# A change to a kernel

A Trainium2 kernel in raw Bass. Each change is traced through the code before it is run; then its result is given, and at the end why.

## The inputs

From the reference program:

~~~python
kernel_name = 'mk_sandwich_d1_jaxref_r4_d1c13b'
_drawn_inputs = setup_inputs
def setup_inputs(seed: int=0):
    np.random.seed(seed)
    _w = jnp.asarray
    def _L0_attn_setup():
        import jax, jax.numpy as jnp
        import numpy as np
        EMBED_DIM = 512
        NUM_HEADS = 16
        HEAD_DIM = EMBED_DIM // NUM_HEADS
        WINDOW = 128
        THETA = 10000.0
        def _rope_cos_sin(seq_len, dim, dtype):
            inv_freq = 1.0 / THETA ** (jnp.arange(0, dim, 2, dtype=jnp.float32) / dim)
            t = jnp.arange(seq_len, dtype=jnp.float32)
            angles = t[:, None] * inv_freq[None, :]
            angles = jnp.repeat(angles, 2, axis=-1)
            return (jnp.cos(angles).astype(dtype), jnp.sin(angles).astype(dtype))
        def _rotate_half(x):
            x2 = x.reshape(*x.shape[:-1], x.shape[-1] // 2, 2)
            rot = jnp.stack([-x2[..., 1], x2[..., 0]], axis=-1)
            return rot.reshape(x.shape)
        key = jax.random.key(seed)
        k1, k2, k3, k4 = jax.random.split(key, 4)
        x = jax.random.normal(k1, (2, 512, EMBED_DIM), dtype=jnp.float32)
        scale = 1.0 / np.sqrt(EMBED_DIM)
        W_qkv = jax.random.normal(k2, (EMBED_DIM, 3 * EMBED_DIM), dtype=jnp.float32) * scale
        W_out = jax.random.normal(k3, (EMBED_DIM, EMBED_DIM), dtype=jnp.float32) * scale
        b_out = jax.random.normal(k4, (EMBED_DIM,), dtype=jnp.float32) * 0.01
        return {'x': x, 'W_qkv': W_qkv, 'W_out': W_out, 'b_out': b_out}
    _L0_attn_in = _L0_attn_setup()
    def _L0_ffn_setup():
        import jax, jax.numpy as jnp
        import numpy as np
        D_MODEL = 512
        D_EXPERT = 2048
        EPS = 1e-08
        def ternary_quant(w):
            scale = jnp.mean(jnp.abs(w)) + EPS
            q = jnp.clip(jnp.round(w / scale), -1.0, 1.0) * scale
            return w + jax.lax.stop_gradient(q - w)
        key = jax.random.key(seed)
        k_x, k_up, k_gate, k_down = jax.random.split(key, 4)
        std_in = 1.0 / np.sqrt(D_MODEL)
        std_exp = 1.0 / np.sqrt(D_EXPERT)
        return {'x': jax.random.normal(k_x, (4, 512, D_MODEL), dtype=jnp.float32), 'W_up': jax.random.normal(k_up, (D_EXPERT, D_MODEL), dtype=jnp.float32) * std_in, 'W_gate': jax.random.normal(k_gate, (D_EXPERT, D_MODEL), dtype=jnp.float32) * std_in, 'W_down': jax.random.normal(k_down, (D_MODEL, D_EXPERT), dtype=jnp.float32) * std_exp}
    _L0_ffn_in = _L0_ffn_setup()
    _d = {'L0_attn_x': _L0_attn_in['x'], 'L0_attn_W_qkv': _L0_attn_in['W_qkv'], 'L0_attn_W_out': _L0_attn_in['W_out'], 'L0_attn_b_out': _L0_attn_in['b_out'], 'L0_ffn_W_up': _L0_ffn_in['W_up'], 'L0_ffn_W_gate': _L0_ffn_in['W_gate'], 'L0_ffn_W_down': _L0_ffn_in['W_down']}
    _x0 = _d['L0_attn_x']
    _d['L0_attn_x'] = jax.random.normal(jax.random.fold_in(jax.random.key(seed), 1), (2, 2048, 512), dtype=_x0.dtype)
    del _x0
    return _d
def setup_inputs(seed=0):
    import zlib
    import numpy as np
    out = dict(_drawn_inputs(seed))
    spreads = {}
    factors = {}
    for name, (base, spread) in spreads.items():
        noise = np.random.default_rng([zlib.crc32(name.encode()), seed]).standard_normal(out[name].shape)
        drawn = base * np.exp(spread * noise) if base else spread * noise
        out[name] = jnp.asarray(drawn.astype(out[name].dtype))
    for name, factor in factors.items():
        out[name] = (out[name] * factor).astype(out[name].dtype)
    return out
~~~

## The kernel

This version passes the check below. Parts that the changes do not touch are left out, as marked.

~~~python
from contextlib import ExitStack
import numpy as np
import concourse.bass as bass
from concourse import mybir
P = 128
F32 = mybir.dt.float32
F16 = mybir.dt.float16
F8 = mybir.dt.float8e4
I32 = mybir.dt.int32
ALU = mybir.AluOpType
ACT = mybir.ActivationFunctionType
AX = mybir.AxisListType
D = 512
H = 16
HD = D // H
WINDOW = P
F = 2048
BATCH, SEQ = 2, 2048
TOK = BATCH * SEQ
MT = 512
NM = TOK // MT
TT = MT // P
DC = D // P
FC = F // P
NG = H // 4
STEPS = TT * 2
UNITS = NG * STEPS
ALL_UNITS = NM * UNITS
VALUES = HD + 1
PER_BATCH = SEQ // MT
EPS = 1e-5
QKV_SCALE = 32.0
P_SCALE = 2.0 ** 14
XN_SCALE = 2.0 ** 10
H_SCALE = 2.0 ** -3
NEG = -1.0e38
LAG = 3
LEAD = 2
BY_PE = LEAD * UNITS
PROBS, PARTS, TURNED = 4, 2, 4
HT = 2
HALVES = 2 * NM
PAIRS = FC // 2
ALL_PAIRS = HALVES * PAIRS
HELD = 4
DOWN_LAG = 2
FF_FIRST = LEAD * UNITS
TAIL = ALL_UNITS + LAG + 2
END = FF_FIRST + 2 * (ALL_PAIRS + DOWN_LAG) + 8
CHUNK = 512
CHUNKS = D * F // P // CHUNK
PIECE = 2 * CHUNK
PIECES = D * F // P // PIECE
FILLER = [
    [("Q", 2, (0, 1))],
    [("Q", 2, (2, 3))],
    [("K", 2, (0, 1))],
    [("K", 2, (2, 3))],
    [("V", 1, (0, 1))],
    [("V", 1, (2, 3)), ("OT", 3, ())],
    [("Y", 0, (0, 1))],
    [("Y", 0, (2, 3))],
    [("Y", 1, (0, 1))],
    [("Y", 1, (2, 3))],
    [("V", 2, (0, 1))],
    [("V", 2, (2, 3))],
    [("Q", 3, (0, 1))],
    [("Q", 3, (2, 3)), ("K", 3, (0,))],
    [("K", 3, (1, 2))],
    [("K", 3, (3,)), ("Y", 2, (0,))],
    [("Y", 2, (1, 2))],
    [("Y", 2, (3,)), ("V", 3, (0,))],
    [("V", 3, (1, 2))],
    [("V", 3, (3,)), ("T", 0, ()), ("T", 1, ())],
    [("T", 2, ()), ("T", 3, ()), ("Q", 0, (0, 1))],
    [("Q", 0, (2, 3))],
    [("K", 0, (0, 1))],
    [("K", 0, (2, 3))],
    [("Y", 3, (0, 1))],
    [("Y", 3, (2, 3))],
    [("Q", 1, (0, 1))],
    [("Q", 1, (2, 3))],
    [("K", 1, (0, 1))],
    [("K", 1, (2, 3)), ("OT", 0, ())],
    [("OT", 1, ()), ("OT", 2, ()), ("V", 0, (0,))],
    [("V", 0, (1, 2, 3))],
]
BEFORE = ([("T", t) for t in range(TT)]
          + [("Q", 0), ("K", 0), ("V", 0), ("Q", 1), ("K", 1)])
SUM_SLOTS = {12: 0, 22: 1, 32: 2}
def tile_of(kind, idx, i):
    if kind == "Y" or (kind, idx) == ("OT", 3):
        return i - 1
    if kind == "T" or kind == "V" and idx == 0 or kind in ("Q", "K") and idx <= 1:
        return i + 1
    return i
def pieces_at(s):
    i, u = divmod(s, UNITS)
    if i > NM:
        return []
    pieces = [(kind, idx, tile_of(kind, idx, i), chunks) for kind, idx, chunks in FILLER[u]]
    sums = [("M", SUM_SLOTS[s], 0, ())] if s in SUM_SLOTS else []
    return sums + [p for p in pieces if 0 <= p[2] < NM and not (i == 0 and (p[2] < 0 or p[:3] in PREPARED))]
PREPARED = [(kind, idx, 0) for kind, idx in BEFORE]
JOBS = list(PREPARED)
ENDS = [[] for _ in range(END)]
STARTS = [[] for _ in range(END)]
for _s in range(END):
    for _p in pieces_at(_s):
        if _p[:3] not in JOBS:
            JOBS.append(_p[:3])
            STARTS[_s].append(_p[:3])
        if _p[3] in ((), ) or _p[3][-1] == TT - 1:
            ENDS[_s].append(_p[:3])
NUMBER = {job: n for n, job in enumerate(JOBS)}
assert [j for e in ENDS for j in e] == JOBS[len(BEFORE):]
ENDED = {job: s for s, e in enumerate(ENDS) for job in e}
def last_with_three_banks():
    return max(n for n, job in enumerate(JOBS) if job in PREPARED or ENDED[job] <= FF_FIRST - 6)
THREE = last_with_three_banks()
BANK, PRIOR = [], []
for _n in range(len(JOBS)):
    BANK.append(_n % 3 if _n <= THREE else [b for b in (0, 1) if b != (BANK[-1] if BANK[-1] < 2 else BANK[-2])][0])
    PRIOR.append(max((m for m in range(_n) if BANK[m] == BANK[_n]), default=None))
def ff_first_slot(half):
    return FF_FIRST + 2 * PAIRS * half
def ff_jobs_at(s):
    jobs = []
    for half in range(HALVES):
        for t in range(HT):
            if s == ff_first_slot(half) - HT + t:
                jobs.append(("FT", half * HT + t))
    q, odd = divmod(s - FF_FIRST, 2)
    if 0 <= q < ALL_PAIRS:
        jobs.append(("G" if odd else "U", q))
    return jobs
FF_JOBS, FF_BANK, FF_PRIOR = [], [], []
for _s in range(END):
    for _job in ff_jobs_at(_s):
        _n = len(FF_JOBS)
        FF_JOBS.append(_job)
        if _s < TAIL:
            FF_BANK.append(2)
        else:
            FF_BANK.append([3, 4, 2][_n % 3])
        FF_PRIOR.append(max((m for m in range(_n) if FF_BANK[m] == FF_BANK[_n]), default=None))
FF_NUMBER = {job: n for n, job in enumerate(FF_JOBS)}
def at_least(engine, semaphore, value):
    if value > 0:
        engine.wait_ge(semaphore, value)
def high_units(s):
    if s < BY_PE:
        return [s - 1] if s else []
    return ([s - 1] if s == BY_PE else []) + ([s] if s < ALL_UNITS else [])
def layer(nc, x, w_qkv, w_out, b_out, w_up, w_gate, w_down, cos_t, sin_t, bands, ident_in, out):
    with ExitStack() as ctx:
        def sb(name, shape, dt=F32):
            return ctx.enter_context(nc.sbuf_tensor(name, shape, dt))
        def ps(name):
            return ctx.enter_context(nc.psum_tensor(name, [P, 512], F32))
        def sem(name):
            return ctx.enter_context(nc.semaphore(name))
        def sems(name, count):
            return [sem(f"{name}{k}") for k in range(count)]
        W = sb("W", [P, 3, DC, D])
        Wo = sb("Wo", [P, DC, D])
        ternary = [sb("up_q", [P, DC, F], F8), sb("gate_q", [P, DC, F], F8), sb("down_q", [P, FC, D], F8)]
        up_q, gate_q, down_q = ternary
        flat = [t[:].rearrange("p c n -> p (c n)") for t in ternary]
        ident = sb("ident", [P, P])
        minus_half = sb("minus_half", [P, TT])
        bias_bc = sb("bias_bc", [P, D])
        cosT = sb("cosT", [P, MT])
        sinT = sb("sinT", [P, MT])
        band = sb("band", [P, 2 * P])
        band0 = sb("band0", [P, 2 * P])
        x_in = sb("x_in", [P, TT, D])
        xnT = sb("xnT", [P, DC, MT])
        st_x, mv_x = sb("st_x", [P, TT, 6]), sb("mv_x", [P, TT, 2])
        var_x, rstd_x, minus_mean_x, shift_x = (sb(n, [P, TT]) for n in ("var_x", "rstd_x", "minus_mean_x", "shift_x"))
        rot = sb("rot", [P, 2, MT])
        swp = sb("swp", [P, MT])
        split = sb("split", [P, 2, 2, MT], F16)
        Qp = sb("Qp", [P, 2, 4, MT], F16)
        Kp = sb("Kp", [P, 2, 4, MT], F16)
        Kc = sb("Kc", [P, H, P], F16)
        Vp = sb("Vp", [P, 2, TT, 4, 2 * VALUES], F16)
        Vc = sb("Vc", [P, H, 2 * VALUES], F16)
        prob = sb("prob", [P, PROBS, 2, 2 * P])
        peak = sb("peak", [P, PROBS, 2])
        parts = sb("parts", [P, PARTS, 2, 4 * P], F16)
        turned = sb("turned", [P, TURNED, 8, P], F16)
        o_raw = sb("o_raw", [P, 2, 4, VALUES])
        rinv = sb("rinv", [P, 2, 4])
        o_n = sb("o_n", [P, NG, TT, 4, HD])
        oT = sb("oT", [P, NG, MT])
        y_sb = sb("y_sb", [P, 2, D])
        st_y, mv_y = sb("st_y", [P, TT, 6]), sb("mv_y", [P, TT, 2])
        var_y, rstd_y, minus_mean_y, shift_y = (sb(n, [P, TT]) for n in ("var_y", "rstd_y", "minus_mean_y", "shift_y"))
        X1 = sb("X1", [P, 2 * TT, D])
        xf = sb("xf", [P, HT, D])
        st_f, mv_f = sb("st_f", [P, HT, 6]), sb("mv_f", [P, HT, 2])
        var_f, rstd_f, minus_mean_f, shift_f = (sb(n, [P, HT]) for n in ("var_f", "rstd_f", "minus_mean_f", "shift_f"))
        xT_hi = sb("xT_hi", [P, 2, DC, HT * P], F16)
        xT_lo = sb("xT_lo", [P, 2, DC, HT * P], F16)
        room = sb("room", [P, 8 * CHUNK])
        sig = room[:, 0:2 * CHUNK].rearrange("p (b n) -> p b n", b=2)
        hid = room[:, 2 * CHUNK:4 * CHUNK].rearrange("p (b n) -> p b n", b=2)
        h = room[:, 4 * CHUNK:].bitcast(F16).rearrange("p (b s n) -> p b s n", b=HELD, s=2)
        raw_sum = room[:, 0:4 * CHUNK].rearrange("p (b n) -> p b n", b=2)
        raw_cut = room[:, 4 * CHUNK:].rearrange("p (b n) -> p b n", b=2)
        y2 = sb("y2", [P, HT, D])
        ones = y2[:, 0, 0:P]
        st_z, mv_z = sb("st_z", [P, HT, 6]), sb("mv_z", [P, HT, 2])
        var_z, pow_z, rstd_z, minus_mean_z, shift_z = (
            sb(n, [P, HT]) for n in ("var_z", "pow_z", "rstd_z", "minus_mean_z", "shift_z"))
        wmax, wmax_all, p2, p2_inv, p2_sq = (sb(n, [P, 1]) for n in ("wmax", "wmax_all", "p2", "p2_inv", "p2_sq"))
        wmax_parts = sb("wmax_parts", [P, 3])
        p2_bits = sb("p2_bits", [P, 1], I32)
        w_scale, neg_score_scale, o_scale = (sb(n, [P, 1]) for n in ("w_scale", "neg_score_scale", "o_scale"))
        partial = sb("partial", [P, 3, CHUNKS])
        total, w_mean, half_mean, minus_half_mean = (
            sb(n, [P, 3]) for n in ("total", "w_mean", "half_mean", "minus_half_mean"))
        mean_prod = sb("mean_prod", [P, 2])
        sig_scale, y_scale, y_scale_sq = (sb(n, [P, 1]) for n in ("sig_scale", "y_scale", "y_scale_sq"))
        spill = nc.dram_tensor("spill", [2, 2, P, MT], F16).ap()
        J_ps = [ps(f"J{b}") for b in range(3)]
        S_ps = [ps("S0"), ps("S1")]
        O_ps = ps("O")
        Y_ps = [ps("Y0"), ps("Y1")]
        FF_ps = [J_ps[0], J_ps[1], J_ps[2], S_ps[0], S_ps[1]]
        PT_ps = Y_ps
        x_loaded, x1_loaded = sems("x_loaded", TT), sems("x1_loaded", 2 * TT)
        w_in = [sem(f"w_{part}_in") for part in "qkv"]
        wo_in, ident_loaded, band_in, bias_in, table_in = (
            sem("wo_in"), sem("ident_loaded"), sem("band_in"), sem("bias_in"), sem("table_in"))
        q_spilled, k_spilled, q_packed, k_packed = sem("q_spilled"), sem("k_spilled"), sem("q_packed"), sem("k_packed")
        k_carried, v_carried = sems("k_carried", 2), sems("v_carried", 2)
        p_turned = sems("p_turned", TURNED)
        sum_loaded, cut_loaded = sems("sum_loaded", 2), sems("cut_loaded", 2)
        stored = sems("stored", 2 * TT)
        set_up, wmax_parts_done, wmax_done, wmax_spread, scales = (
            sem("set_up"), sem("wmax_parts_done"), sem("wmax_done"), sem("wmax_spread"), sem("scales"))
        score_done, logit_done, exp_done, pt_done = sem("score_done"), sem("logit_done"), sem("exp_done"), sem("pt_done")
        p_hi_done, p_lo_done, av_done = sem("p_hi_done"), sem("p_lo_done"), sem("av_done")
        o_read, o_inv, o_norm = sem("o_read"), sem("o_inv"), sem("o_norm")
        job_full = sem("job_full")
        cos_done, swap_done, v_hi_done, v_lo_done = (
            sem("cos_done"), sem("swap_done"), sem("v_hi_done"), sem("v_lo_done"))
        xnT_done, oT_done, y_copied = sem("xnT_done"), sem("oT_done"), sem("y_copied")
        sin_done, rot_done, r_hi_done, r_lo_done = sem("sin_done"), sem("rot_done"), sem("r_hi_done"), sem("r_lo_done")
        x_stats, x_mv, x_var, x_rstd, x_shift, xn_done = (
            sem("x_stats"), sem("x_mv"), sem("x_var"), sem("x_rstd"), sem("x_shift"), sem("xn_done"))
        y_stats, y_mv, y_var, y_rstd, y_shift = (
            sem("y_stats"), sem("y_mv"), sem("y_var"), sem("y_rstd"), sem("y_shift"))
        yn_done, x1_done = sem("yn_done"), sem("x1_done")
        f_stats, f_mv, f_var, f_rstd, f_shift, xf_done = (
            sem("f_stats"), sem("f_mv"), sem("f_var"), sem("f_rstd"), sem("f_shift"), sem("xf_done"))
        ft_done, xT_hi_done, xT_lo_done = sem("ft_done"), sem("xT_hi_done"), sem("xT_lo_done")
        up_done, gate_done, sig_done, su_done, hid_done = (
            sem("up_done"), sem("gate_done"), sem("sig_done"), sem("su_done"), sem("hid_done"))
        h_hi_done, h_lo_done, down_done = sem("h_hi_done"), sem("h_lo_done"), sem("down_done")
        z_copied, z_stats, z_mv, z_var, z_pow, z_rstd, z_shift, z_done, o_done = (
            sem("z_copied"), sem("z_stats"), sem("z_mv"), sem("z_var"), sem("z_pow"), sem("z_rstd"),
            sem("z_shift"), sem("z_done"), sem("o_done"))
        abs_done, total_done, mean_done, thresholds, below_done, cut_done, means = (
            sem("abs_done"), sem("total_done"), sem("mean_done"), sem("thresholds"), sem("below_done"),
            sem("cut_done"), sem("means"))
        x_rows = x.rearrange("b (n p) d -> p (b n) d", p=P)
        out_rows = out.rearrange("b (n p) d -> p (b n) d", p=P)
        def emptied(engine, job):
            kind, idx, tile = job
            if kind in ("Q", "K"):
                at_least(engine, swap_done, 2 * (tile * NG + idx) + (1 if kind == "Q" else 2))
            elif kind == "V":
                at_least(engine, v_lo_done, tile * NG + idx + 1)
            elif kind == "OT":
                at_least(engine, oT_done, tile * NG + idx + 1)
            elif kind == "T":
                at_least(engine, xnT_done, tile * TT + idx + 1)
            elif kind == "Y":
                at_least(engine, y_copied, tile * TT + idx + 1)
            elif kind == "M":
                at_least(engine, total_done, idx + 1)
        def ff_emptied(engine, job):
            kind, n = job
            if kind == "FT":
                at_least(engine, xT_lo_done, n + 1)
            elif kind == "U":
                at_least(engine, su_done, n + 1)
            elif kind == "G":
                at_least(engine, hid_done, n + 1)
        def sum_chunks_at(s):
            return [c for c in range(3 * CHUNKS) if s == 1 + c * 5 // 8]
        def cut_chunks_at(s):
            return [c for c in range(3 * CHUNKS) if s == 16 + c]
        block = ctx.enter_context(nc.Block())
        @block.sync
        def _(sp):
            def load_x(tile, t):
                at_least(sp, job_full, NUMBER[("T", t, tile - 1)] + 1 if tile else 0)
                sp.dma_start(x_in[:, t, :], x_rows[:, tile * TT + t, :]).then_inc(x_loaded[t], 16)
            def load_x1(tile, t):
                k = tile % 2 * TT + t
                at_least(sp, stored[k], 16 * (tile // 2))
                sp.dma_start(X1[:, k, :], x_rows[:, tile * TT + t, :]).then_inc(x1_loaded[k], 16)
            def store(n):
                k = n % (2 * TT)
                sp.wait_ge(o_done, n + 1)
                sp.dma_start(out_rows[:, n, :], X1[:, k, :]).then_inc(stored[k], 16)
            def raw(n, begin):
                w = (w_up, w_gate, w_down)[n]
                cols = w.shape[1]
                rows = w.rearrange("(c p) n -> p c n", p=P)
                first, at = divmod(begin, cols)
                if cols >= PIECE:
                    return rows[:, first, at:at + PIECE]
                return rows[:, first:first + PIECE // cols, :]
            def load_for_sum(m):
                n, k = divmod(m, PIECES)
                at_least(sp, abs_done, 2 * (m - 1))
                where = raw_sum[:, m % 2, :]
                if n == 2:
                    where = where.rearrange("p (c n) -> p c n", n=D)
                sp.dma_start(where, raw(n, k * PIECE)).then_inc(sum_loaded[m % 2], 16)
            def load_for_cut(m):
                n, k = divmod(m, PIECES)
                at_least(sp, cut_done, 2 * (m - 1))
                where = raw_cut[:, m % 2, :]
                if n == 2:
                    where = where.rearrange("p (c n) -> p c n", n=D)
                sp.dma_start(where, raw(n, k * PIECE)).then_inc(cut_loaded[m % 2], 16)
            def turn(U):
                at_least(sp, av_done, U + 1 - TURNED)
                sp.wait_ge(p_lo_done, U + 1)
                sp.dma_start_transpose(out=turned[:, U % TURNED],
                                       in_=parts[:, U % PARTS].rearrange("p s k -> p (s k)")
                                       ).then_inc(p_turned[U % TURNED], 16)
            def spill_q(i, g):
                n = i * NG + g
                sp.wait_ge(r_lo_done, 2 * n + 1)
                at_least(sp, q_packed, 64 * n)
                sp.dma_start(spill[0].rearrange("s p t -> p s t"), split[:, 0]).then_inc(q_spilled, 16)
            def pack_q(i, g):
                n = i * NG + g
                sp.wait_ge(q_spilled, 16 * (n + 1))
                at_least(sp, score_done, (n - 1) * STEPS)
                for row, part in enumerate((0, 0, 1, 1)):
                    sp.dma_start(Qp[row * HD:(row + 1) * HD, g % 2],
                                 spill[0, part].rearrange("(h d) t -> d h t", h=4)).then_inc(q_packed, 16)
            def spill_k(i, g):
                n = i * NG + g
                sp.wait_ge(r_lo_done, 2 * n + 2)
                at_least(sp, k_packed, 64 * n)
                sp.dma_start(spill[1].rearrange("s p t -> p s t"), split[:, 1]).then_inc(k_spilled, 16)
            def pack_k(i, g):
                n = i * NG + g
                sp.wait_ge(k_spilled, 16 * (n + 1))
                at_least(sp, score_done, (n - 1) * STEPS)
                at_least(sp, k_carried[g % 2], 16 * (n // 2))
                for row, part in enumerate((0, 1, 0, 1)):
                    sp.dma_start(Kp[row * HD:(row + 1) * HD, g % 2],
                                 spill[1, part].rearrange("(h d) t -> d h t", h=4)).then_inc(k_packed, 16)
            def carry_k(i, g):
                sp.wait_ge(score_done, (i * NG + g) * STEPS + 2)
                sp.dma_start(Kc[:, 4 * g:4 * g + 4, :], Kp[:, g % 2, :, MT - P:MT]).then_inc(k_carried[g % 2], 16)
            def carry_v(i, g):
                sp.wait_ge(av_done, (i * NG + g) * STEPS + 2)
                sp.dma_start(Vc[:, 4 * g:4 * g + 4, :], Vp[:, g % 2, TT - 1, :, :]).then_inc(v_carried[g % 2], 16)
            def load_tables(tile):
                sp.wait_ge(cos_done, 2 * NG * tile)
                sp.wait_ge(sin_done, 2 * NG * tile)
                sp.dma_start(cosT[:], cos_t[tile]).then_inc(table_in, 16)
                sp.dma_start(sinT[:], sin_t[tile]).then_inc(table_in, 16)
# ... lines 375 to 406 left out
            for s in range(END):
                i, u = divmod(s, UNITS)
                if BY_PE <= s < ALL_UNITS:
                    turn(s)
                for move, g, ahead in moves.get(u, ()):
# ... lines 412 to 433 left out
        def _(pool):
# ... lines 435 to 441 left out
            def rstd_of_x(i):
                pool.wait_ge(x_mv, TT * (i + 1))
                pool.tensor_scalar(var_x[:], mv_x[:, :, 1], EPS, None, ALU.add).then_inc(x_var, 1)
                pool.tensor_scalar(minus_mean_x[:], mv_x[:, :, 0], -1.0, None, ALU.mult).then_inc(x_var, 1)
                pool.wait_ge(x_var, 2 * i + 1)
                pool.tensor_tensor(rstd_x[:], var_x[:], minus_half[:], ALU.pow).then_inc(x_rstd, 1)
                pool.wait_ge(x_rstd, i + 1)
                pool.wait_ge(x_var, 2 * i + 2)
                pool.tensor_tensor(shift_x[:], minus_mean_x[:], rstd_x[:], ALU.mult).then_inc(x_shift, 1)
            def rstd_of_y(i, t):
                n = i * TT + t + 1
                pool.wait_ge(y_mv, n)
                pool.tensor_scalar(var_y[:, t:t + 1], mv_y[:, t, 1:2], EPS, None, ALU.add).then_inc(y_var, 1)
                pool.tensor_scalar(minus_mean_y[:, t:t + 1], mv_y[:, t, 0:1], -1.0, None, ALU.mult).then_inc(y_var, 1)
                pool.wait_ge(y_var, 2 * n - 1)
                pool.tensor_tensor(rstd_y[:, t:t + 1], var_y[:, t:t + 1], minus_half[:, t:t + 1],
                                   ALU.pow).then_inc(y_rstd, 1)
                pool.wait_ge(y_rstd, n)
                pool.wait_ge(y_var, 2 * n)
                pool.tensor_tensor(shift_y[:, t:t + 1], minus_mean_y[:, t:t + 1], rstd_y[:, t:t + 1],
                                   ALU.mult).then_inc(y_shift, 1)
            def rstd_of_half(half):
                pool.wait_ge(f_mv, HT * (half + 1))
                pool.tensor_scalar(var_f[:], mv_f[:, :, 1], EPS, None, ALU.add).then_inc(f_var, 1)
                pool.tensor_scalar(minus_mean_f[:], mv_f[:, :, 0], -1.0, None, ALU.mult).then_inc(f_var, 1)
                pool.wait_ge(f_var, 2 * half + 1)
                pool.tensor_tensor(rstd_f[:], var_f[:], minus_half[:, 0:HT], ALU.pow).then_inc(f_rstd, 1)
                pool.wait_ge(f_rstd, half + 1)
                pool.wait_ge(f_var, 2 * half + 2)
                pool.tensor_tensor(shift_f[:], minus_mean_f[:], rstd_f[:], ALU.mult).then_inc(f_shift, 1)
# ... lines 472 to 484 left out
            def times_sin(i, a, g):
                n = 2 * (i * NG + g) + a + 1
                pool.wait_ge(swap_done, n)
                pool.tensor_tensor(swp[:], swp[:], sinT[:], ALU.mult).then_inc(sin_done, 1)
            def add(i, a, g):
                n = 2 * (i * NG + g) + a + 1
                pool.wait_ge(cos_done, n)
                pool.wait_ge(sin_done, n)
                pool.tensor_tensor(rot[:, a, :], rot[:, a, :], swp[:], ALU.add).then_inc(rot_done, 1)
            def low(i, a, g):
                n = 2 * (i * NG + g) + a + 1
                pool.wait_ge(r_hi_done, n)
                pool.tensor_tensor(split[:, a, 1], rot[:, a, :], split[:, a, 0], ALU.subtract).then_inc(r_lo_done, 1)
            def normalise(K):
                i, k = divmod(K, UNITS // 2)
                g, t = divmod(k, TT)
                if t == 0 and i:
                    pool.wait_ge(job_full, NUMBER[("OT", g, i - 1)] + 1)
                pool.wait_ge(o_inv, K + 1)
                pool.tensor_tensor(o_n[:, g, t, :, :], o_raw[:, K % 2, :, 0:HD],
                                   rinv[:, K % 2, :].unsqueeze(2).to_broadcast([P, 4, HD]), ALU.mult).then_inc(o_norm, 1)
            def residual(n):
                k = n % (2 * TT)
                pool.wait_ge(x1_loaded[k], 16 * (n // (2 * TT) + 1))
                pool.wait_ge(yn_done, n + 1)
                pool.tensor_tensor(X1[:, k, :], X1[:, k, :], y_sb[:, n % 2, :], ALU.add).then_inc(x1_done, 1)
            def hidden_low(q):
                pool.wait_ge(h_hi_done, q + 1)
                pool.tensor_tensor(h[:, q % HELD, 1, :], hid[:, q % 2, :], h[:, q % HELD, 0, :],
                                   ALU.subtract).then_inc(h_lo_done, 1)
            def finish(n):
                k = n % (2 * TT)
                pool.wait_ge(z_done, n + 1)
                pool.tensor_tensor(X1[:, k, :], X1[:, k, :], y2[:, n % HT, :], ALU.add).then_inc(o_done, 1)
# ... lines 519 to 527 left out
            for s in range(END):
                i, u = divmod(s, UNITS)
                for kind, g, tile in ENDS[s - 2] if s >= 2 else ():
                    if kind in ("Q", "K"):
                        low(tile, "QK".index(kind), g)
                for kind, g, tile in ENDS[s]:
                    if kind in ("Q", "K"):
                        times_sin(tile, "QK".index(kind), g)
                        add(tile, "QK".index(kind), g)
                if s % 2 == 0 and 0 <= s - LAG - 1 < ALL_UNITS:
                    normalise((s - LAG - 1) // 2)
                if u == 9 and i + 1 < NM:
# ... lines 540 to 559 left out
        def _(act):
# ... lines 561 to 579 left out
            def rotated_high(job):
                kind, g, tile = job
                a = "QK".index(kind)
                n = tile * NG + g
                act.wait_ge(rot_done, 2 * n + a + 1)
                at_least(act, (q_spilled, k_spilled)[a], 16 * n)
                nc.scalar.activation(split[:, a, 0], rot[:, a, :], ACT.Copy).then_inc(r_hi_done, 1)
            def exp(U):
                act.wait_ge(logit_done, U + 1)
                for a in range(2):
                    e = nc.scalar.activation(prob[:, U % PROBS, a, :], prob[:, U % PROBS, a, :], ACT.Exp,
                                             bias=peak[:, U % PROBS, a:a + 1], scale=-1.0)
                e.then_inc(exp_done, 1)
            def p_high(U):
                if U < BY_PE:
                    act.wait_ge(pt_done, U + 1)
                    at_least(act, av_done, U + 1 - TURNED)
                    nc.scalar.activation(turned[:, U % TURNED, 0:4, :].rearrange("p c q -> p (c q)"), PT_ps[U % 2][:],
                                         ACT.Copy, scale=P_SCALE).then_inc(p_hi_done, 1)
                else:
                    act.wait_ge(exp_done, U + 1)
                    k = U - PARTS
                    if k >= BY_PE:
                        act.wait_ge(p_turned[k % TURNED], 16 * ((k - BY_PE) // TURNED + 1))
                    nc.scalar.activation(parts[:, U % PARTS, 0, :], prob[:, U % PROBS].rearrange("p h k -> p (h k)"),
                                         ACT.Copy, scale=P_SCALE).then_inc(p_hi_done, 1)
            def layer_norm(i, t):
                act.wait_ge(x_shift, i + 1)
                nc.scalar.activation(x_in[:, t, :], x_in[:, t, :], ACT.Identity,
                                     bias=shift_x[:, t:t + 1], scale=rstd_x[:, t:t + 1]).then_inc(xn_done, 1)
            def y_normalise(n):
                t = n % TT
                act.wait_ge(y_shift, n + 1)
                nc.scalar.activation(y_sb[:, n % 2, :], y_sb[:, n % 2, :], ACT.Identity,
                                     bias=shift_y[:, t:t + 1], scale=rstd_y[:, t:t + 1]).then_inc(yn_done, 1)
            def ff_layer_norm(n):
                t = n % HT
                act.wait_ge(f_shift, n // HT + 1)
                at_least(act, ft_done, n + 1 - HT)
                nc.scalar.activation(xf[:, t, :], X1[:, n % (2 * TT), :], ACT.Identity,
                                     bias=shift_f[:, t:t + 1], scale=rstd_f[:, t:t + 1]).then_inc(xf_done, 1)
            def ff_transposed(n):
                half, t = divmod(n, HT)
                act.wait_ge(ft_done, n + 1)
                bank = FF_ps[FF_BANK[FF_NUMBER[("FT", n)]]]
                nc.scalar.activation(xT_hi[:, half % 2, :, t * P:(t + 1) * P], bank[:].rearrange("p (c q) -> p c q", c=DC),
                                     ACT.Copy, scale=XN_SCALE).then_inc(xT_hi_done, 1)
            def gate_curve(q):
                act.wait_ge(up_done, q + 1)
                at_least(act, hid_done, q - 1)
                nc.scalar.activation(sig[:, q % 2, :], FF_ps[FF_BANK[FF_NUMBER[("U", q)]]][:], ACT.Tanh,
                                     scale=sig_scale[:]).then_inc(sig_done, 1)
            def hidden_high(q):
                act.wait_ge(hid_done, q + 1)
                at_least(act, down_done, 2 * (q - HELD + 1))
                nc.scalar.activation(h[:, q % HELD, 0, :], hid[:, q % 2, :], ACT.Copy).then_inc(h_hi_done, 1)
            def z_copy(n):
                half, t = divmod(n, HT)
                act.wait_ge(down_done, 2 * (half * PAIRS + PAIRS - 1) + t + 1)
                at_least(act, o_done, n + 1 - HT)
                nc.scalar.activation(y2[:, t, :], Y_ps[t][:], ACT.Copy).then_inc(z_copied, 1)
            def z_normalise(n):
                t = n % HT
                act.wait_ge(z_shift, n + 1)
                nc.scalar.activation(y2[:, t, :], y2[:, t, :], ACT.Identity,
                                     bias=shift_z[:, t:t + 1], scale=rstd_z[:, t:t + 1]).then_inc(z_done, 1)
            def absolute_sum(c):
                m = c // 2
                act.wait_ge(sum_loaded[m % 2], 16 * (m // 2 + 1))
                chunk = raw_sum[:, m % 2, c % 2 * CHUNK:(c % 2 + 1) * CHUNK]
                nc.scalar.activation(chunk, chunk, ACT.Abs,
                                     accum_out=partial[:, c // CHUNKS, c % CHUNKS:c % CHUNKS + 1]).then_inc(abs_done, 1)
# ... lines 652 to 662 left out
            for s in range(END):
                i, u = divmod(s, UNITS)
                if s + 1 < ALL_UNITS:
                    exp(s + 1)
                for job in ENDS[s]:
# ... lines 668 to 697 left out
        def _(dve):
            def layer_norm_stats(i, t):
                dve.wait_ge(x_loaded[t], 16 * (i + 1))
                nc.vector.bn_stats(st_x[:, t, :], x_in[:, t, :]).then_inc(x_stats, 1)
            def layer_norm_moments(i):
                for t in range(TT):
                    dve.wait_ge(x_stats, i * TT + t + 1)
                    nc.vector.bn_aggr(mv_x[:, t, :], st_x[:, t, :]).then_inc(x_mv, 1)
# ... lines 706 to 761 left out
            def logits(U):
                i, u = divmod(U, UNITS)
                mask = band0 if u // 2 % TT == 0 and i % PER_BATCH == 0 else band
                dve.wait_ge(score_done, U + 1)
                at_least(dve, p_lo_done, U + 1 - PROBS)
                for a in range(2):
                    e = nc.vector.tensor_tensor_reduce(
                        out=prob[:, U % PROBS, a, :], in0=S_ps[U % 2][:, a * 2 * P:(a + 1) * 2 * P],
                        in1=mask[:], scale=neg_score_scale[:], scalar=3.0e38,
                        op0=ALU.add, op1=ALU.min, accum_out=peak[:, U % PROBS, a:a + 1])
                e.then_inc(logit_done, 1)
            def p_low(U):
                dve.wait_ge(p_hi_done, U + 1)
                if U < BY_PE:
                    nc.vector.scalar_tensor_tensor(turned[:, U % TURNED, 4:8, :].rearrange("p c q -> p (c q)"),
                                                   PT_ps[U % 2][:], P_SCALE,
                                                   turned[:, U % TURNED, 0:4, :].rearrange("p c q -> p (c q)"),
                                                   ALU.mult, ALU.subtract).then_inc(p_lo_done, 1)
                else:
                    nc.vector.scalar_tensor_tensor(parts[:, U % PARTS, 1, :],
                                                   prob[:, U % PROBS].rearrange("p h k -> p (h k)"),
                                                   P_SCALE, parts[:, U % PARTS, 0, :],
                                                   ALU.mult, ALU.subtract).then_inc(p_lo_done, 1)
            def sum_halves(K):
                dve.wait_ge(av_done, 2 * K + 2)
                at_least(dve, o_norm, K - 1)
                nc.vector.tensor_reduce(
                    o_raw[:, K % 2],
                    O_ps[:, 0:4 * 2 * VALUES].rearrange("p (h s d) -> p h d s", h=4, s=2),
                    AX.X, ALU.add).then_inc(o_read, 1)
                dve.wait_ge(o_read, K + 1)
                nc.vector.reciprocal(rinv[:, K % 2, :], o_raw[:, K % 2, :, HD]).then_inc(o_inv, 1)
            def y_statistics(n):
                t = n % TT
                dve.wait_ge(y_copied, n + 1)
                nc.vector.bn_stats(st_y[:, t, :], y_sb[:, n % 2, :]).then_inc(y_stats, 1)
                dve.wait_ge(y_stats, n + 1)
                nc.vector.bn_aggr(mv_y[:, t, :], st_y[:, t, :]).then_inc(y_mv, 1)
            def ff_statistics(n):
                t = n % HT
                dve.wait_ge(x1_done, n + 1)
                nc.vector.bn_stats(st_f[:, t, :], X1[:, n % (2 * TT), :]).then_inc(f_stats, 1)
                dve.wait_ge(f_stats, n + 1)
                nc.vector.bn_aggr(mv_f[:, t, :], st_f[:, t, :]).then_inc(f_mv, 1)
            def ff_transposed(n):
                half, t = divmod(n, HT)
                dve.wait_ge(xT_hi_done, n + 1)
                bank = FF_ps[FF_BANK[FF_NUMBER[("FT", n)]]]
                nc.vector.scalar_tensor_tensor(xT_lo[:, half % 2, :, t * P:(t + 1) * P],
                                               bank[:].rearrange("p (c q) -> p c q", c=DC), XN_SCALE,
                                               xT_hi[:, half % 2, :, t * P:(t + 1) * P],
                                               ALU.mult, ALU.subtract).then_inc(xT_lo_done, 1)
            def gated(q):
                dve.wait_ge(sig_done, q + 1)
                nc.vector.scalar_tensor_tensor(sig[:, q % 2, :], sig[:, q % 2, :], 1.0,
                                               FF_ps[FF_BANK[FF_NUMBER[("U", q)]]][:],
                                               ALU.add, ALU.mult).then_inc(su_done, 1)
            def hidden(q):
                dve.wait_ge(su_done, q + 1)
                dve.wait_ge(gate_done, q + 1)
                at_least(dve, h_lo_done, q - 1)
                nc.vector.scalar_tensor_tensor(hid[:, q % 2, :], FF_ps[FF_BANK[FF_NUMBER[("G", q)]]][:],
                                               0.5 * H_SCALE / XN_SCALE ** 2, sig[:, q % 2, :],
                                               ALU.mult, ALU.mult).then_inc(hid_done, 1)
            def z_statistics(n):
                t = n % HT
                dve.wait_ge(z_copied, n + 1)
                nc.vector.bn_stats(st_z[:, t, :], y2[:, t, :]).then_inc(z_stats, 1)
                dve.wait_ge(z_stats, n + 1)
                nc.vector.bn_aggr(mv_z[:, t, :], st_z[:, t, :]).then_inc(z_mv, 1)
            for t in range(TT):
                layer_norm_stats(0, t)
            layer_norm_moments(0)
            for part in range(3):
                dve.wait_ge(w_in[part], 16)
                nc.vector.tensor_reduce(wmax_parts[:, part:part + 1], W[:, part].rearrange("p c n -> p (c n)"), AX.X,
                                        ALU.max, apply_absolute_value=True).then_inc(wmax_parts_done, 1)
            dve.wait_ge(wmax_parts_done, 3)
            nc.vector.tensor_reduce(wmax[:], wmax_parts[:], AX.X, ALU.max).then_inc(wmax_done, 1)
            dve.wait_ge(wmax_spread, 1)
            nc.vector.tensor_scalar(p2_bits[:], wmax_all[:].bitcast(I32), 0x7F800000, None,
                                    ALU.bitwise_and).then_inc(scales, 1)
            dve.wait_ge(scales, 1)
            nc.vector.tensor_scalar(p2[:], p2_bits[:].bitcast(F32), 2.0 ** -33, None, ALU.max).then_inc(scales, 1)
            dve.wait_ge(scales, 2)
            nc.vector.reciprocal(p2_inv[:], p2[:]).then_inc(scales, 1)
            nc.vector.tensor_tensor(p2_sq[:], p2[:], p2[:], ALU.mult).then_inc(scales, 1)
            nc.vector.tensor_scalar(o_scale[:], p2[:], 1.0 / QKV_SCALE, None, ALU.mult).then_inc(scales, 1)
            dve.wait_ge(scales, 4)
            nc.vector.tensor_scalar(w_scale[:], p2_inv[:], QKV_SCALE, None, ALU.mult).then_inc(scales, 1)
            nc.vector.tensor_scalar(neg_score_scale[:], p2_sq[:], -float(np.float32(HD ** -0.5)) / QKV_SCALE ** 2,
                                    None, ALU.mult).then_inc(scales, 1)
            dve.wait_ge(scales, 7)
            dve.wait_ge(set_up, 6)
            for job in PREPARED:
                empty(job)
            dve.wait_ge(band_in, 32)
            logits(0)
            logits(1)
            dve.wait_ge(bias_in, 16)
            for s in range(END):
                i, u = divmod(s, UNITS)
                if s + 2 < ALL_UNITS:
                    logits(s + 2)
                for job in ENDS[s]:
                    empty(job)
                for U in high_units(s):
                    p_low(U)
                if s % 2 == 0 and 0 <= s - LAG - 1 < ALL_UNITS:
                    sum_halves((s - LAG - 1) // 2)
                if i + 1 < NM:
                    if 4 <= u < 4 + TT:
                        layer_norm_stats(i + 1, u - 4)
                    if u == 8:
                        layer_norm_moments(i + 1)
                for kind, t, tile in ENDS[s - 1] if s >= 1 else ():
                    if kind == "Y":
                        y_statistics(tile * TT + t)
                for c in cut_chunks_at(s):
                    cut(c)
                for half in range(HALVES):
                    first = ff_first_slot(half)
                    for t in range(HT):
                        if s == first - 9 + t:
                            ff_statistics(half * HT + t)
                        if s == first - HT + t:
                            ff_transposed(half * HT + t)
                        if s == first + 2 * (PAIRS + DOWN_LAG) - 2 + t + 1:
                            z_statistics(half * HT + t)
                q, odd = divmod(s - FF_FIRST, 2)
                if 0 <= q < ALL_PAIRS:
                    if odd:
                        hidden(q)
                    else:
                        gated(q)
        @block.tensor
        def _(pe):
            def score(U):
                i, u = divmod(U, UNITS)
                g, t, pair = u // STEPS, u // 2 % TT, u % 2
                if u % STEPS == 0:
                    n = i * NG + g
                    pe.wait_ge(q_packed, 64 * (n + 1))
                    pe.wait_ge(k_packed, 64 * (n + 1))
                at_least(pe, logit_done, U - 1)
                for a in range(2):
                    head = 2 * pair + a
                    q = Qp[:, g % 2, head, t * P:(t + 1) * P]
                    at = a * 2 * P
                    if t == 0:
                        pe.matmul(S_ps[U % 2][:, at:at + P], q, Kc[:, 4 * g + head, :], start=True, stop=True)
                        e = pe.matmul(S_ps[U % 2][:, at + P:at + 2 * P], q, Kp[:, g % 2, head, 0:P],
                                      start=True, stop=True)
                    else:
                        e = pe.matmul(S_ps[U % 2][:, at:at + 2 * P], q, Kp[:, g % 2, head, (t - 1) * P:(t + 1) * P],
                                      start=True, stop=True)
                e.then_inc(score_done, 1)
            def transpose_probs(U):
                pe.wait_ge(exp_done, U + 1)
                at_least(pe, p_lo_done, U - 1)
                for a in range(4):
                    e = pe.transpose(PT_ps[U % 2][:, a * P:(a + 1) * P],
                                     prob[:, U % PROBS, a // 2, (a % 2) * P:(a % 2 + 1) * P], ident[:])
                e.then_inc(pt_done, 1)
            def weighted_values(U):
                i, u = divmod(U, UNITS)
                g, t, pair = u // STEPS, u // 2 % TT, u % 2
                if u % STEPS == 0:
                    pe.wait_ge(v_lo_done, i * NG + g + 1)
                if U < BY_PE:
                    pe.wait_ge(p_lo_done, U + 1)
                else:
                    pe.wait_ge(p_turned[U % TURNED], 16 * ((U - BY_PE) // TURNED + 1))
                if pair == 0:
                    at_least(pe, o_read, U // 2)
                for a in range(2):
                    head = 2 * pair + a
                    dst = O_ps[:, head * 2 * VALUES:(head + 1) * 2 * VALUES]
                    for n, (key_tile, part) in enumerate(((0, 0), (1, 0), (0, 1), (1, 1))):
                        if t == 0 and key_tile == 0:
                            v = Vc[:, 4 * g + head, :]
                        else:
                            v = Vp[:, g % 2, t - 1 + key_tile, head, :]
                        e = pe.matmul(dst, turned[:, U % TURNED, 4 * part + 2 * a + key_tile, :], v,
                                      start=(n == 0), stop=(n == 3))
                e.then_inc(av_done, 1)
            def work(kind, g, tile, chunks):
                dst = J_ps[BANK[NUMBER[(kind, g, tile)]]]
                e = None
                if kind == "V":
                    if 0 in chunks:
                        pe.wait_ge(w_in[2], 16)
                        pe.wait_ge(xnT_done, TT * (tile + 1))
                    for t in chunks:
                        for c in range(DC):
                            e = pe.matmul(dst[:, t * P:(t + 1) * P], xnT[:, c, t * P:(t + 1) * P],
                                          W[:, 2, c, g * P:(g + 1) * P], start=(c == 0), stop=(c == DC - 1))
                    return e if TT - 1 in chunks else None
                if kind in ("Q", "K"):
                    part = "QK".index(kind)
                    if 0 in chunks:
                        pe.wait_ge(w_in[part], 16)
                        pe.wait_ge(xnT_done, TT * (tile + 1))
                    for c in chunks:
                        e = pe.matmul(dst[:], W[:, part, c, g * P:(g + 1) * P], xnT[:, c, :],
                                      start=(c == 0), stop=(c == DC - 1))
                    return e if DC - 1 in chunks else None
                if kind == "Y":
                    if 0 in chunks:
                        pe.wait_ge(wo_in, 16)
                        pe.wait_ge(oT_done, NG * (tile + 1))
                    for c in chunks:
                        e = pe.matmul(dst[:], oT[:, c, g * P:(g + 1) * P], Wo[:, c, :],
                                      start=(c == 0), stop=(c == NG - 1))
                    return e if NG - 1 in chunks else None
                if kind == "M":
                    pe.wait_ge(abs_done, CHUNKS * (g + 1))
                    return pe.matmul(dst[:, 0:CHUNKS], ones, partial[:, g, :], start=True, stop=True)
                if kind == "OT":
                    pe.wait_ge(o_norm, (tile * NG + g + 1) * TT)
                    src = [o_n[:, g, t].rearrange("p h d -> p (h d)") for t in range(TT)]
                else:
                    pe.wait_ge(xn_done, tile * TT + g + 1)
                    src = [x_in[:, g, c * P:(c + 1) * P] for c in range(DC)]
                for t in range(TT):
                    e = pe.transpose(dst[:, t * P:(t + 1) * P], src[t], ident[:])
                return e
            def fill(kind, g, tile, chunks):
                n = NUMBER[(kind, g, tile)]
                if 0 in chunks or not chunks:
                    if PRIOR[n] is not None:
                        emptied(pe, JOBS[PRIOR[n]])
                e = work(kind, g, tile, chunks)
                if e is not None:
                    e.then_inc(job_full, 1)
            def ff_work(job):
                kind, q = job
                n = FF_NUMBER[job]
                dst = FF_ps[FF_BANK[n]]
                if FF_PRIOR[n] is not None:
                    ff_emptied(pe, FF_JOBS[FF_PRIOR[n]])
                elif FF_BANK[n] == 2:
                    emptied(pe, JOBS[max(m for m in range(len(JOBS)) if BANK[m] == 2)])
                else:
                    pe.wait_ge(logit_done, ALL_UNITS)
                if kind == "FT":
                    pe.wait_ge(xf_done, q + 1)
                    for c in range(DC):
                        e = pe.transpose(dst[:, c * P:(c + 1) * P], xf[:, q % HT, c * P:(c + 1) * P], ident[:])
                    e.then_inc(ft_done, 1)
                    return
                half, pair = divmod(q, PAIRS)
                if pair == 0:
                    pe.wait_ge(xT_lo_done, HT * (half + 1))
                if half == 0:
                    matrix = 0 if kind == "U" else 1
                    pe.wait_ge(cut_done, CHUNKS * (matrix + 1))
                w = up_q if kind == "U" else gate_q
                for a in range(2):
                    c = 2 * pair + a
                    for k in range(DC):
                        for part, xT in enumerate((xT_hi, xT_lo)):
                            e = pe.matmul(dst[:, a * HT * P:(a + 1) * HT * P], w[:, k, c * P:(c + 1) * P],
                                          xT[:, half % 2, k, :],
                                          start=(k == 0 and part == 0), stop=(k == DC - 1 and part == 1))
                e.then_inc(up_done if kind == "U" else gate_done, 1)
            def down(q, t):
                half, pair = divmod(q, PAIRS)
                pe.wait_ge(h_lo_done, q + 1)
                if q == 0:
                    pe.wait_ge(cut_done, 3 * CHUNKS)
                    pe.wait_ge(p_lo_done, BY_PE)
                if pair == 0:
                    at_least(pe, z_copied, (half - 1) * HT + t + 1)
                for a in range(2):
                    for part in range(2):
                        e = pe.matmul(Y_ps[t][:], h[:, q % HELD, part, (a * HT + t) * P:(a * HT + t + 1) * P],
                                      down_q[:, 2 * pair + a, :],
                                      start=(pair == 0 and a == 0 and part == 0),
                                      stop=(pair == PAIRS - 1 and a == 1 and part == 1))
                e.then_inc(down_done, 1)
            pe.wait_ge(ident_loaded, 16)
            pe.wait_ge(set_up, 6)
            for kind, g, tile in PREPARED:
                whole = () if kind == "T" else (0, 1, 2, 3)
                fill(kind, g, tile, whole)
            score(0)
            score(1)
            for s in range(END):
                if 1 <= s <= BY_PE:
                    transpose_probs(s - 1)
                if s + 2 < ALL_UNITS:
                    score(s + 2)
                for kind, g, tile, chunks in pieces_at(s):
                    fill(kind, g, tile, chunks)
                if 0 <= s - LAG < ALL_UNITS:
                    weighted_values(s - LAG)
                q, t = divmod(s - FF_FIRST, 2)
                if 0 <= q - DOWN_LAG < ALL_PAIRS:
                    down(q - DOWN_LAG, t)
                for job in ff_jobs_at(s):
                    ff_work(job)
def rope_tables():
    inv_freq = np.float32(1.0) / np.power(np.float32(10000.0), np.arange(0, HD, 2, dtype=np.float32) / np.float32(HD))
    angle = (np.arange(SEQ, dtype=np.float32)[:, None] * inv_freq[None, :]).astype(np.float64)
    sign = np.where(np.arange(HD) % 2 == 0, -1.0, 1.0)
    cos = np.repeat(np.cos(angle), 2, axis=1)
    sin = np.repeat(np.sin(angle), 2, axis=1) * sign
    def by_tile(t):
        t = np.tile(t.T.astype(np.float32), (P // HD, 1))
        t = t.reshape(P, PER_BATCH, MT).transpose(1, 0, 2)
        return np.ascontiguousarray(np.tile(t, (BATCH, 1, 1)))
    return by_tile(cos), by_tile(sin)
def band_masks():
    q, k = np.arange(P)[:, None], np.arange(2 * P)[None, :]
    seen = (k >= q) & (k <= q + WINDOW)
    masks = np.zeros((2, P, 2 * P), np.float32)
    for first, mask in zip((True, False), masks):
        mask[~(seen & ((k >= P) | (not first)))] = NEG
    return masks
def kernel(L0_attn_x, L0_attn_W_qkv, L0_attn_W_out, L0_attn_b_out, L0_ffn_W_up, L0_ffn_W_gate, L0_ffn_W_down):
    import concourse.bacc as bacc
    from concourse.bass_utils import run_bass_kernel_spmd
    cos_t, sin_t = rope_tables()
    arrays = {
        "x": np.ascontiguousarray(L0_attn_x),
        "w_qkv": np.ascontiguousarray(np.asarray(L0_attn_W_qkv).reshape(D, D, 3).transpose(2, 0, 1)),
        "w_out": np.ascontiguousarray(L0_attn_W_out),
        "b_out": np.ascontiguousarray(L0_attn_b_out),
        "w_up": np.ascontiguousarray(np.asarray(L0_ffn_W_up).T),
        "w_gate": np.ascontiguousarray(np.asarray(L0_ffn_W_gate).T),
        "w_down": np.ascontiguousarray(np.asarray(L0_ffn_W_down).T),
        "cos_t": cos_t,
        "sin_t": sin_t,
        "bands": band_masks(),
        "ident": np.eye(P, dtype=np.float32),
    }
    nc = bacc.Bacc("TRN2", target_bir_lowering=False, num_devices=1)
    ins = [nc.dram_tensor(f"in_{k}", a.shape, mybir.dt.from_np(a.dtype), kind="ExternalInput").ap()
           for k, a in arrays.items()]
    out = nc.dram_tensor("out_x", (BATCH, SEQ, D), F32, kind="ExternalOutput").ap()
    layer(nc, *ins, out)
    r = run_bass_kernel_spmd(nc, [{f"in_{k}": a for k, a in arrays.items()}], core_ids=[0])
    return r.results[0]["out_x"]
~~~

## The check

Each version is built for the chip and then run in the instruction-level simulator with its race detector on. The run must end, and the outputs must be finite and agree with the reference within bounds. A version can fail by a data race, a semaphore race, a deadlock, NaN or inf, wrong values, a read of memory that it has not written, or a refusal by the build. The simulator fills memory that was never written with NaN and refuses most reads of bytes that still belong to an earlier tile.

## Change 1, to the kernel above

~~~diff
--- before.py
+++ after.py
@@ -36,7 +36,7 @@
 NEG = -1.0e38
 LAG = 3
 LEAD = 2
-BY_PE = LEAD * UNITS
+BY_PE = 0
 PROBS, PARTS, TURNED = 4, 2, 4
 HT = 2
 HALVES = 2 * NM
@@ -151,7 +151,7 @@
 def high_units(s):
     if s < BY_PE:
         return [s - 1] if s else []
-    return ([s - 1] if s == BY_PE else []) + ([s] if s < ALL_UNITS else [])
+    return ([s - 1] if s == BY_PE > 0 else []) + ([s] if s < ALL_UNITS else [])
 def layer(nc, x, w_qkv, w_out, b_out, w_up, w_gate, w_down, cos_t, sin_t, bands, ident_in, out):
     with ExitStack() as ctx:
         def sb(name, shape, dt=F32):
@@ -1030,7 +1030,7 @@
                 pe.wait_ge(h_lo_done, q + 1)
                 if q == 0:
                     pe.wait_ge(cut_done, 3 * CHUNKS)
-                    pe.wait_ge(p_lo_done, BY_PE)
+                    at_least(pe, p_lo_done, BY_PE)
                 if pair == 0:
                     at_least(pe, z_copied, (half - 1) * HT + t + 1)
                 for a in range(2):
~~~

### Trace

1. Hunks in order.
 - `BY_PE = 0`, formerly 64. Touches `p_high`, `p_low`, the `turn` guard, `weighted_values`, the `transpose_probs` guard, `high_units`; buffers `parts`, `turned`, banks `PT_ps = Y_ps`; semaphores `pt_done`, `p_turned`, `p_hi_done`, `p_lo_done`.
 - `high_units`: chained comparison `s == BY_PE > 0`.
 - `down`: wait on `p_lo_done` becomes `at_least`, which skips a value of 0.

2. Constants: `STEPS` 8, `UNITS` 32, `ALL_UNITS` 256. At s=0 `s < BY_PE` is false; `0 == 0 and 0 > 0` is false; the list is `[0]`. At s=100 it is `[100]`, at 255 `[255]`, at 256 `[]`. Each unit appears once, in order. The unedited line would have given unit -1 at s=0; the edit removes it.

3. Is anything left waiting on PE transposes? `if 1 <= s <= BY_PE` is never true, so `pt_done` stays 0. Its printed waiter is inside `if U < BY_PE` in `p_high`, never taken. `FF_FIRST = LEAD * UNITS` stays 64, so banks and FF slots do not move.

4. `parts` ring of two. `p_high(0)` and `p_high(1)` have k=-2, -1 and take no turn wait; no earlier DMA reads those slots. `p_high(2)`: k=0, waits `p_turned[0]` >= 16. `p_high(6)`: k=4, waits `p_turned[0]` >= 32. `p_high(255)`: k=253, `p_turned[1]` >= 16*64. The slot is rewritten only after its DMA has landed. `p_low(U)` follows through `p_hi_done`, and `turn(U)` waits `p_lo_done` U+1, so both halves exist before the DMA reads.

5. `turned` ring of four. `turn(0..3)` need no `av_done`. `turn(4)` waits `av_done` >= 1, `turn(255)` waits 252. Unit 0 is read at slot 3 after `p_turned[0]` >= 16, unit 4 after 32, unit 255 after 1024. Can two DMAs share a `p_turned` semaphore in flight? `turn(U+4)` needs `av_done` U+1, which follows the PE wait for the whole of turn U. Each semaphore has one DMA in flight, as the DMA page of the Trainium skill wants. ACT and DVE no longer write `turned`.

6. `prob` ring of four: `logits(4)` waits `p_lo_done` >= 1. `p_low(0)` waited for `p_high(0)`, so both readers are finished. `exp(U)` is ahead of `p_high(U)` by `exp_done`, not by queue order alone.

7. Layout: the DMA turns eight 128-column blocks of `parts` (part, head, key half); the PE reads `4 * part + 2 * a + key_tile`, the same order. Dtype is F16, destination SBUF, 128 partitions, scale `P_SCALE` on both halves. Arithmetic matches the PE form, so values should agree.

8. Crossbar streams: the printed transposing DMAs are all issued from SP. The Trainium skill's DMA page warns about two transposing streams; packs, spills and loads are plain, and none of the printed code transposes from another queue.

9. `down(0, t)`: the old wait kept matmuls off `Y_ps` while `PT_ps` was read. Nothing writes or reads those banks before `down` now, and its first matmul has `start=True`. Skipping the wait exposes nothing.

10. Can the start lock? PE issues scores 0 and 1, then slot 0 score(2). DVE does logits 0, 1, 2, then `p_low(0)`. ACT runs `exp(1)`, then `p_high(0)`. SP turn(0) follows, PE reads unit 0 at slot 3. `p_high(2)` needs turn(0), whose inputs come from slot 0. Trip 100: `p_high(100)` needs turn(98), which needs `av_done` 95, reached at PE slot 97. The chain goes backwards only.

11. Moves of tiles 0 and 1 now share SP with turns. `moves.get(u, ())` is keyed by u, so the carries and packs issued there meet the turns as they do in tiles 2 to 7; their counts scale with i.

12. Loads that only exist in early slots are new neighbours. `load_for_sum(m)` waits `abs_done` 2(m-1), `load_for_cut(m)` waits `cut_done` 2(m-1). Chunk 2m-3 is cut at DVE slot 13+2m, whose `p_low` needs turn(11+2m). A cycle arises only if SP reaches that load before turn(11+2m), that is at SP slot 10+2m or earlier. Issued just after the freeing chunk it is safe, since turn(s) precedes the other work in SP slot s. The issuing lines (412 to 433) and the body of `cut` are left out; the question stays open.

13. Weighing: rings, counts, order and banks hold in the printed lines. The riskiest new access is the DMA into `turned` from slot 0, closed by `at_least(sp, av_done, U + 1 - TURNED)` and `sp.wait_ge(p_lo_done, U + 1)`. The remaining risk is a deadlock through the unseen early loads. The forecast is a pass.

Verdict before the run: it passes the check (chance of passing: 77 in 100).

### Result

The version passed the check. It also gave the right result on a Trainium2 chip.

## Why change 1 passed

A near version read memory that it had not written, or went out of bounds:

~~~text
RuntimeError: Attempt to read data for psum tensor Y1 (id: 8) accessed memory that's uninitialized
~~~

From that version to this one:

~~~diff
--- before.py
+++ after.py
@@ -152,5 +152,5 @@
     if s < BY_PE:
         return [s - 1] if s else []
-    return ([s - 1] if s == BY_PE else []) + ([s] if s < ALL_UNITS else [])
+    return ([s - 1] if s == BY_PE > 0 else []) + ([s] if s < ALL_UNITS else [])
 def layer(nc, x, w_qkv, w_out, b_out, w_up, w_gate, w_down, cos_t, sin_t, bands, ident_in, out):
     with ExitStack() as ctx:
~~~

The easiest place to break was slot 0. With `BY_PE = 0`, `s < BY_PE` is false at s=0 and `s == BY_PE` is true. The old expression therefore gives `[-1, 0]`.

For unit -1, `U < BY_PE` still holds. `p_high` and `p_low` then take the PE branch and read `PT_ps[U % 2]`, index 1, which is `Y_ps[1]`, bank Y1. The guard `1 <= s <= BY_PE` never admits `transpose_probs`, so nothing has written that bank. The near version's message names Y1 as uninitialized, which fits. It does not name the reader: it may be ACT in `p_high(-1)` or DVE in `p_low(-1)`. Their waits, on `pt_done` and `p_hi_done`, are for a value of 0 and hold neither back, and the ACT call site is left out. The rule is the check's own, no read of unwritten memory.

`s == BY_PE > 0` makes the list `[0]`; it is the only difference between the versions. The passing kernel was protected by `BY_PE` being 64: unit 63 was a real unit, transposed at slot 64.

Every unit now takes the DMA path. `p_turned[k % TURNED]` guards reuse of `parts`, and `at_least(sp, av_done, U + 1 - TURNED)` guards `turned`. The chip run also gave the right result.

The trace in hindsight. The forecast was right. Step 2 decided it: it showed that the unedited line would give unit -1 at s=0 and that the edit removes it. It did not follow that unit to the Y1 read, though step 9 noted that nothing touches those banks before `down`. The ring counts recompute: 16*64 is 1024 for unit 255, and `turn(255)` waits for 252. Step 10 relied on an ACT order whose loop is partly left out. Steps 11 and 12 rested on the unseen SP moves, load slots and `cut`. The pass settles step 12's doubt about a deadlock for this build, and the chip run completed too.

To carry over. When a phase boundary constant is set to zero, evaluate each comparison with it at the first trip, and follow any index of -1 through Python's modulo to the buffer it selects and to that buffer's writer.
